# A change to a kernel

A Trainium2 kernel in raw Bass. Each change is traced through the code before it is run; then its result is given, and at the end why.

## The inputs

From the reference program:

~~~python
kernel_name = 'mk_conv_preact_d2_conv_nchw64_8ecc4f'
_drawn_inputs = setup_inputs
def setup_inputs(seed: int = 0):
    np.random.seed(seed)
    _w = jnp.asarray
    def _rec_inputs():
        import jax
        import jax.numpy as jnp
        _gk = jax.random.key(seed)
        x = -0.000125 + 0.9999 * jax.random.normal(jax.random.fold_in(_gk, 1), (8, 64, 256, 256), jnp.float32)
        return x
    x = _rec_inputs()
    def _L0_conv_setup():
        import jax, jax.numpy as jnp
        import numpy as np
        from jax import lax
        KERNEL = 3
        STRIDE = 1
        PADDING = 1
        DILATION = 1
        key = jax.random.key(seed)
        k1, k2, k3, k4, k5 = jax.random.split(key, 5)
        B, C, H, W = (8, 64, 256, 256)
        x = jax.random.normal(k1, (B, C, H, W), dtype=jnp.float32)
        depthwise_weights = jax.random.normal(k2, (C, 1, KERNEL, KERNEL), dtype=jnp.float32)
        pointwise_weights = jax.random.normal(k3, (C, C, 1, 1), dtype=jnp.float32)
        attention_weights = jax.random.normal(k4, (C, C), dtype=jnp.float32)
        global_attention_weight = jax.random.normal(k5, (C, C), dtype=jnp.float32)
        return {'x': x, 'depthwise_weights': depthwise_weights, 'pointwise_weights': pointwise_weights, 'attention_weights': attention_weights, 'global_attention_weight': global_attention_weight}
    _L0_conv_all = _L0_conv_setup()
    _L0_conv_in = {k: v for k, v in _L0_conv_all.items() if k in ('depthwise_weights', 'pointwise_weights', 'attention_weights', 'global_attention_weight', )}
    del _L0_conv_all
    def _L1_conv_setup():
        import jax, jax.numpy as jnp
        import numpy as np
        from jax import lax
        B, CIN, COUT, K, H, W = (32, 64, 64, 3, 160, 160)
        STRIDE, PAD = (1, 1)
        key = jax.random.key(seed)
        kx, kw = jax.random.split(key)
        x = jax.random.normal(kx, (B, CIN, H, W), dtype=jnp.float32)
        fan_in, fan_out = (CIN * K * K, COUT * K * K)
        std = float(np.sqrt(2.0 / (fan_in + fan_out)))
        w = jax.random.normal(kw, (COUT, CIN, K, K), dtype=jnp.float32) * std
        return {'x': x, 'w': w}
    _L1_conv_all = _L1_conv_setup()
    _L1_conv_in = {k: v for k, v in _L1_conv_all.items() if k in ('w', )}
    del _L1_conv_all
    return {
        "x": x,
        "L0_conv_depthwise_weights": _L0_conv_in["depthwise_weights"],
        "L0_conv_pointwise_weights": _L0_conv_in["pointwise_weights"],
        "L0_conv_attention_weights": _L0_conv_in["attention_weights"],
        "L0_conv_global_attention_weight": _L0_conv_in["global_attention_weight"],
        "L1_conv_w": _L1_conv_in["w"],
    }
def setup_inputs(seed=0):
    import zlib
    import numpy as np
    out = dict(_drawn_inputs(seed))
    spreads = {}
    factors = {}
    for name, (base, spread) in spreads.items():
        noise = np.random.default_rng([zlib.crc32(name.encode()), seed]).standard_normal(out[name].shape)
        drawn = base * np.exp(spread * noise) if base else spread * noise
        out[name] = jnp.asarray(drawn.astype(out[name].dtype))
    for name, factor in factors.items():
        out[name] = (out[name] * factor).astype(out[name].dtype)
    return out
~~~

## The kernel

This version passes the check below.

~~~python
from contextlib import ExitStack
import concourse.bass as bass
import numpy as np
from concourse import mybir
F32 = mybir.dt.float32
F16 = mybir.dt.float16
I16 = mybir.dt.int16
I32 = mybir.dt.int32
ALU = mybir.AluOpType
ACT = mybir.ActivationFunctionType
AX = mybir.AxisListType
RMAX = bass.bass_isa.ReduceOp.max
ds = bass.ds
C = 64
G = 4
RING = 41
LAG = 3
BEFORE = 35
SLOTS = 17
PIECES = 16
EPS = 1e-5
PACK = 1536.0
MAGIC = 12582912.0
XSCALE = 64.0
WEXP = 2.0 ** 14
class Chunk:
    def __init__(self, v, off):
        self.i = 4 * v + off
        self.par = off % 2
        self.q = off % 4
        self.half = 2 * v + off // 2
    def at(self, *numbers):
        return isinstance(self.i, int) and self.i in numbers
def conv_preact(nc, x, att, gatt, pwT, dw, w1T, w1n, ident, same_group, members, out):
    NB, _, H, W = x.shape
    NP = H // 2
    NC = NP // G
    NH = NC // 2
    HW = W // 2
    PW = W + 2
    HPW = HW + 2
    CE = G * W
    NPIECE = NC // PIECES if NC % PIECES == 0 else 1
    NPIECES = NC // NPIECE
    assert NC == 32
    xv = x.rearrange("b c (s r) w -> b r c s w", r=2)
    ov = out.rearrange("b c (s r) w -> b r c s w", r=2)
    def place(img, i):
        return (img * NC + i) % RING * CE
    def taken(img, ch):
        at = place(img, ch.i)
        first = 0 if ch.at(0) else 1
        if ch.at(NC - 1):
            return [(at + W, 1, G - 1)]
        after = place(img, ch.i + 1)
        if after == at + CE:
            return [(at + first * W, first, G + 1 - first)]
        return [(at + first * W, first, G - first), (after, G, 1)]
    def kept(ch):
        if ch.at(0):
            return [(0, 0, 1), (1, 1, G)]
        return [(G * ch.q + 1, 1, G - 1 if ch.at(NC - 1) else G)]
    def again(ch):
        return [(0, G, 1)] if ch.q == 3 and not ch.at(NC - 1) else []
    def packed(ch):
        return [(G * ch.q + 1, 1, G - 1)] + again(ch) if ch.q == 3 else kept(ch)
    def together(ch):
        return [(0, 0, G + 1)] if ch.at(0) else kept(ch) + again(ch)
    def buf(ch, j):
        return 2 * G - 1 if j == 0 else G * ch.par + j - 1
    ALL = NB * NC
    def parts_at(t):
        return range(NC, NC + 3) if t == 0 else range(NC + 3, NC + 5) if t == 1 else range(t + BEFORE, t + BEFORE + 1)
    AGGR_STEP, GROUP_STEP, SCALE_STEP = NC - 4, NC - 3, NC - 2
    with ExitStack() as ctx:
        def sb(name, shape, dt):
            return ctx.enter_context(nc.sbuf_tensor(name, shape, dt))
        def sem(name):
            return ctx.enter_context(nc.semaphore(name))
        psA = ctx.enter_context(nc.psum_tensor("psA", [128, 2, CE], F32))
        psB = ctx.enter_context(nc.psum_tensor("psB", [128, 2, CE // 2], F32))
        psL = ctx.enter_context(nc.psum_tensor("psL", [128, 2, CE // 2], F32))
        ring = sb("ring", [128, RING * CE], F32)
        xc = sb("xc", [128, G + 1, W], F32)
        xn = sb("xn", [128, 2 * G, PW], F16)
        xh = sb("xh", [128, SLOTS, PW], F16)
        xl = sb("xl", [128, SLOTS, PW], F16)
        sg = sb("sg", [128, 2 * G, PW], F16)
        pk = sb("pk", [128, SLOTS - 1, HPW], F16)
        rnd = sb("rnd", [128, G, HW], F32)
        W0 = sb("W0", [128, 2, 3, 4, C], F16)
        W1 = sb("W1", [128, 3, 3, C], F16)
        bnt = sb("bnt", [128, 2 * NC, 6], F32)
        colp = sb("colp", [128, 2, NC], F32)
        sums = sb("sums", [128, 2, 6], F32)
        coef = sb("coef", [128, 6], F32)
        counts = sb("counts", [128, 6], F32)
        parts6 = sb("parts6", [128, 2, 6], F32)
        MG = sb("MG", [128, 128], F32)
        grp = sb("grp", [128, 128], F32)
        member = sb("member", [128, 4], F32)
        small = sb("small", [C, 2, 4], F32)
        xflat = xc[:].rearrange("p a w -> p (a w)")
        W0f = xflat[:, 0:768].rearrange("p (d k m) -> p d k m", d=3, k=4)
        w0tf = sg[:].rearrange("p a w -> p (a w)").bitcast(F32)[:, 0:768]
        W0t = w0tf.rearrange("p (d k m) -> p d k m", d=3, k=4)
        rflat = ring[:, (RING - 1) * CE:RING * CE]
        w1m = rflat[:, 0:9 * C]
        dwt = rflat[:, 13 * C:13 * C + 9]
        attx, expd = (rflat[0:C, (9 + 2 * k) * C:(11 + 2 * k) * C].rearrange("p (a c) -> p a c", a=2)
                      for k in range(2))
        nflat = xn[:].rearrange("p a w -> p (a w)").bitcast(F32)
        pwt, idt, GT = (nflat[0:C, k * C:(k + 1) * C] for k in range(3))
        MT = nflat[:, 3 * C:4 * C]
        U2, soft = (nflat[0:C, k * C:(k + 2) * C].rearrange("p (a c) -> p a c", a=2) for k in (4, 6))
        GG = nflat[0:C, 8 * C:10 * C]
        w1t = pk[:].rearrange("p s w -> p (s w)")[:, 0:2 * 9 * C].bitcast(F32).rearrange("p (t c) -> p t c", t=9)
        w1s = xflat[:, 768:1056].bitcast(F16).rearrange("p (t c) -> p t c", t=9)
        wst = sb("wst", [128, 8], F32)
        aggr = sb("aggr", [128, 2], F32)
        aggr4 = sb("aggr4", [128, 2, 4], F32)
        st4 = sb("st4", [128, 3, 4], F32)
        st = sb("st", [128, 12], F32)
        columns = sb("columns", [128, 10], F32)
        magic, spare, early, mean0, rstd0, border, nmean_even, nmean_odd, osc, wmean = (columns[:, k:k + 1]
                                                                                        for k in range(10))
        nmean1 = (nmean_even, nmean_odd)
        att_in = sem("attention_in")
        w_in = sem("w_in")
        w1_in = sem("w1_in")
        piece_in = [sem(f"piece_in{p}") for p in range(NPIECES)]
        ld = [sem("ring_load_even"), sem("ring_load_odd")]
        stored = [sem("store_even"), sem("store_odd")]
        chain = sem("vector_chain")
        stats_chain = sem("stats_chain")
        pz = sem("pool_zeroed")
        exps = sem("exps")
        w1sign = sem("w1sign")
        prep_mm = sem("weight_matmuls")
        mt_rdy = sem("mt_ready")
        w0_blocks = sem("w0_blocks")
        abs_rdy = sem("abs_ready")
        amax_rdy = sem("amax_ready")
        scale_rdy = sem("scale_ready")
        w0_rdy = sem("w0_ready")
        amax_all = sem("amax_all")
        w_rdy = sem("weights_ready")
        gt_rdy = sem("gt_ready")
        u_rdy = sem("u_ready")
        gg_rdy = sem("gg_ready")
        bn_done = sem("bn_done")
        xc_rdy = sem("xc_ready")
        xn_rdy = sem("xhigh_plain_ready")
        xh_rdy = sem("xhigh_ready")
        xh_first = sem("xhigh_first_ready")
        xl_rdy = sem("xlow_ready")
        a_mm = sem("a_products")
        a_post = sem("a_added")
        straight_left = sem("straight_left_bank")
        cross_left = sem("crossing_left_bank")
        sign_left = sem("crossing_left_signs")
        bank_turns = sem("bank_turns")
        border_rdy = sem("border_ready")
        prep_done = sem("preparation_done")
        avg_rdy = sem("avg_ready")
        mean1_rdy = sem("mean1_ready")
        sg_rdy = sem("signs_ready")
        pk_rdy = sem("packed_ready")
        b_mm = sem("b_products")
        rnd_rdy = sem("rounded_ready")
        suma_rdy = sem("suma_ready")
        y_rdy = sem("y_ready")
        aggr_rdy = sem("aggr_ready")
        gath_rdy = sem("stats_gathered")
        var_rdy = sem("var_ready")
        sqrt_rdy = sem("sqrt_ready")
        LO, HI = (0, C), (C, 128)
        def ld_count(g):
            return (g - NC) // 2 + 1
        block = ctx.enter_context(nc.Block())
        @block.sync
        def _(sp):
            def load_chunk(g):
                img, i = divmod(g, NC)
                if g >= NC + 2:
                    sp.wait_ge(ld[g % 2], 32 * (ld_count(g) - 1))
                if g >= RING:
                    sp.wait_ge(stored[(g - RING) % 2], 32 * ((g - RING) // 2 + 1))
                elif g == RING - 1:
                    sp.wait_ge(prep_done, 1)
                    sp.wait_ge(w_rdy, 2)
                at = place(img, i)
                for r in range(2):
                    sp.dma_start(ring[64 * r:64 * r + 64, at:at + CE],
                                 xv[img, r, :, i * G:i * G + G, :]).then_inc(ld[g % 2], 16)
            def store_chunk(g):
                img, i = divmod(g, NC)
                sp.wait_ge(y_rdy, g + 1)
                if g >= 2:
                    sp.wait_ge(stored[g % 2], 32 * (g // 2))
                at = place(img, i)
                for r in range(2):
                    sp.dma_start(ov[img, r, :, i * G:i * G + G, :],
                                 ring[64 * r:64 * r + 64, at:at + CE]).then_inc(stored[g % 2], 16)
            for p in range(NPIECES):
                lo, hi = p * NPIECE, (p + 1) * NPIECE
                sp.dma_start(ring[0:64, lo * CE:hi * CE], xv[0, 0, :, lo * G:hi * G, :]).then_inc(piece_in[p], 16)
            sp.wait_ge(piece_in[NPIECES - 3], 32)
            for g in range(NC, RING):
                load_chunk(g)
            for t in range(ALL):
                if RING <= t + RING - LAG - 2 < ALL:
                    load_chunk(t + RING - LAG - 2)
                if t > LAG:
                    store_chunk(t - LAG - 1)
            for g in range(ALL - LAG - 1, ALL):
                store_chunk(g)
            for g in (ALL - 2, ALL - 1):
                sp.wait_ge(stored[g % 2], 32 * (g // 2 + 1))
        @block.gpsimd
        def _(pool):
            for k, src in enumerate((att, gatt)):
                nc.gpsimd.dma_start(attx[:, k, :], src).then_inc(att_in, 16)
            for dst, src in ((pwt, pwT), (idt, ident), (grp[:], same_group), (member[:], members), (dwt[0:C], dw),
                             (dwt[C:128], dw)):
                nc.gpsimd.dma_start(dst, src).then_inc(w_in, 16)
            for edge in (0, PW - 1):
                nc.gpsimd.memset(xh[:, :, edge:edge + 1], 0.0).then_inc(pz, 1)
                nc.gpsimd.memset(xl[:, :, edge:edge + 1], 0.0).then_inc(pz, 1)
            nc.gpsimd.memset(magic[:], MAGIC).then_inc(pz, 1)
            for k, count in enumerate((1, W, H // 2, H // 2, 1, 1)):
                nc.gpsimd.memset(counts[:, k:k + 1], count).then_inc(pz, 1)
            pool.wait_ge(piece_in[1], 32)
            for dst, src in ((w1t[0:C], w1T), (w1t[C:128], w1T), (w1m[0:C, :], w1n), (w1m[C:128, :], w1n)):
                nc.gpsimd.dma_start(dst, src).then_inc(w1_in, 16)
            pool.wait_ge(amax_rdy, 1)
            nc.gpsimd.partition_all_reduce(wst[:, 1:2], wst[:, 0:1], 128, RMAX).then_inc(amax_all, 1)
            pool.wait_ge(w0_rdy, 2)
            nc.gpsimd.tensor_tensor(W0[:, 1], W0t, W0[:, 0], ALU.subtract).then_inc(w_rdy, 1)
            pool.wait_ge(w_rdy, 2)
            for edge in (0, PW - 1):
                nc.gpsimd.memset(sg[:, :, edge:edge + 1], 0.0).then_inc(pz, 1)
                nc.gpsimd.memset(xn[:, :, edge:edge + 1], 0.0).then_inc(pz, 1)
            def low_part(img, ch):
                n = img * NC + ch.i
                pool.wait_ge(xn_rdy, n + 1)
                for slot, j, rows in kept(ch) + again(ch):
                    k = buf(ch, j)
                    ins = nc.gpsimd.tensor_tensor(xl[:, slot:slot + rows, 1:W + 1], xc[:, j:j + rows],
                                                  xn[:, k:k + rows, 1:W + 1], ALU.subtract)
                ins.then_inc(xl_rdy, 1)
            def image(img):
                for i in range(4):
                    low_part(img, Chunk(0, i))
                with pool.Fori(1, NC // 4 - 1) as v:
                    for q in range(4):
                        low_part(img, Chunk(v, q))
                for i in range(NC - 4, NC):
                    low_part(img, Chunk(0, i))
            image(0)
            with pool.Fori(0, NB - 1) as b:
                image(b + 1)
        @block.scalar
        def _(act):
            def load_pieces(first, end):
                for p in range(first, end):
                    lo, hi = p * NPIECE, (p + 1) * NPIECE
                    nc.scalar.dma_start(ring[64:128, lo * CE:hi * CE],
                                        xv[0, 1, :, lo * G:hi * G, :]).then_inc(piece_in[p], 16)
            load_pieces(0, 6)
            for k in range(2):
                act.wait_ge(chain, 4)
                nc.scalar.activation(expd[:, k, :], attx[:, k, :], ACT.Exp, bias=small[:, k, 1:2],
                                     accum_out=small[:, k, 2:3]).then_inc(exps, 1)
            load_pieces(6, 10)
            act.wait_ge(w1_in, 16 * 4)
            nc.scalar.activation(w1s, w1t, ACT.Sign).then_inc(w1sign, 1)
            act.wait_ge(exps, 2)
            nc.scalar.activation(early[0:C, :], small[:, 1, 2:3], ACT.Sqrt)
            act.wait_ge(w1sign, 1)
            for (p0, p1), rows in ((LO, (1, 0, 2)), (HI, (2, 1, 0))):
                for k, dy in enumerate(rows):
                    ins = nc.scalar.activation(W1[p0:p1, :, k, :], w1s[p0:p1, 3 * dy:3 * dy + 3, :], ACT.Copy)
            ins.then_inc(w_rdy, 1)
            load_pieces(10, 12)
            act.wait_ge(mt_rdy, 1)
            for (p0, p1), rows in ((LO, (2, 1, 1, 0)), (HI, (1, 0, 2, 1))):
                for k, dy in enumerate(rows):
                    for dx in range(3):
                        ins = nc.scalar.activation(W0f[p0:p1, dx, k, :], MT[p0:p1, :], ACT.Copy,
                                                   scale=dwt[p0:p1, 3 * dy + dx:3 * dy + dx + 1])
                if p0 == 0:
                    load_pieces(12, 14)
            ins.then_inc(w0_blocks, 1)
            act.wait_ge(w0_blocks, 1)
            nc.scalar.activation(W0t, W0f, ACT.Abs).then_inc(abs_rdy, 1)
            load_pieces(14, NPIECES)
            act.wait_ge(scale_rdy, 1)
            nc.scalar.activation(W0t, W0f, ACT.Copy, scale=wst[:, 5:6]).then_inc(w0_rdy, 1)
            nc.scalar.activation(W0[:, 0], W0f, ACT.Copy, scale=wst[:, 5:6]).then_inc(w0_rdy, 1)
            act.wait_ge(pz, 15)
            def high_part(img, ch):
                n = img * NC + ch.i
                act.wait_ge(xc_rdy, n + 1)
                if n == 0:
                    nc.scalar.activation(xh[C:128, 0:G + 1, 1:W + 1], xc[0:C], ACT.Copy).then_inc(xh_rdy, 1)
                    return
                if n >= 2:
                    act.wait_ge(a_mm, n - 1)
                    act.wait_ge(xl_rdy, n - 1)
                for slot, j, rows in kept(ch):
                    k = buf(ch, j)
                    ins = nc.scalar.activation(xn[:, k:k + rows, 1:W + 1], xc[:, j:j + rows], ACT.Copy)
                ins.then_inc(xn_rdy, 1)
                for (i0, i1), (o0, o1) in ((LO, HI), (HI, LO)):
                    for slot, j, rows in together(ch):
                        ins = nc.scalar.activation(xh[o0:o1, slot:slot + rows, 1:W + 1], xc[i0:i1, j:j + rows],
                                                   ACT.Copy)
                ins.then_inc(xh_rdy, 1)
            def signs(img, ch):
                n = img * NC + ch.i
                if ch.at(0):
                    act.wait_ge(mean1_rdy, img + 1)
                act.wait_ge(a_post, n + 1 if ch.at(NC - 1) else n + 2)
                if n > 0:
                    act.wait_ge(pk_rdy, n if ch.at(1) else n - 1)
                pieces = taken(img, ch)
                if ch.at(0):
                    at, _, rows = pieces[0]
                    pieces = [(at, 0, 1), (at + W, 1, rows - 1)] + pieces[1:]
                for at, j, rows in pieces:
                    k = buf(ch, j)
                    ins = nc.scalar.activation(sg[:, k:k + rows, 1:W + 1], ring[:, at:at + rows * W], ACT.Sign,
                                               bias=nmean1[img % 2][:, 0:1])
                ins.then_inc(sg_rdy, 1)
            def round_b(img, ch):
                n = img * NC + ch.i
                act.wait_ge(b_mm, n + 1)
                if n >= 1:
                    act.wait_ge(y_rdy, n)
                nc.scalar.activation(rnd[:], psB[:, ch.par], ACT.Identity, bias=magic[:, 0:1],
                                     scale=1.0 / PACK).then_inc(rnd_rdy, 1)
            def square_root(img):
                act.wait_ge(var_rdy, img + 1)
                nc.scalar.activation(st[:, 6:7], st[:, 5:6], ACT.Sqrt).then_inc(sqrt_rdy, 1)
            def high_of(g):
                high_part(g // NC, Chunk(0, g % NC))
            def signs_of(g):
                signs(g // NC, Chunk(0, g % NC))
            def round_of(g):
                round_b(g // NC, Chunk(0, g % NC))
            square_root(0)
            high_of(0)
            for t in range(ALL):
                if t + 1 < ALL:
                    high_of(t + 1)
                if t + 1 >= LAG:
                    signs_of(t + 1 - LAG)
                if t >= LAG:
                    round_of(t - LAG)
                if t % NC == GROUP_STEP and t // NC + 1 < NB:
                    square_root(t // NC + 1)
            for g in range(ALL + 1 - LAG, ALL):
                signs_of(g)
            for g in range(ALL - LAG, ALL):
                round_of(g)
        @block.tensor
        def _(pe):
            pe.wait_ge(w_in, 16 * 6)
            pe.wait_ge(gt_rdy, 1)
            pe.matmul(psL[0:C, 0, 0:C], soft[:, 1, :], idt, start=True, stop=True)
            pe.matmul(psB[0:C, 0, 0:C], pwt, soft[:, 0, :], start=True, stop=True).then_inc(prep_mm, 1)
            pe.wait_ge(u_rdy, 1)
            pe.matmul(psB[:, 1, 0:C], U2.rearrange("p a c -> p (a c)"), GT, start=True,
                      stop=True).then_inc(prep_mm, 1)
            pe.matmul(psL[0:C, 1, 0:2 * C], soft[:, 1, :], grp[0:C, :], start=True, stop=True).then_inc(prep_mm, 1)
            pe.wait_ge(gg_rdy, 1)
            pe.matmul(psL[:, 0, 0:2 * C], U2.rearrange("p a c -> p (a c)"), GG, start=True,
                      stop=True).then_inc(prep_mm, 1)
            def mean_average(img):
                if img > 0:
                    pe.wait_ge(y_rdy, img * NC - LAG - 1)
                pe.wait_ge(border_rdy, img + 1)
                pe.matmul(psL[:, 1, 0:1], MG[:], border, start=True, stop=True).then_inc(avg_rdy, 1)
            def gather_stats(img):
                if img > 0:
                    pe.wait_ge(y_rdy, (img - 1) * NC + GROUP_STEP - LAG - 1)
                pe.wait_ge(aggr_rdy, img + 1)
                pe.matmul(psL[:, 0, 0:8], grp[:], aggr4[:].rearrange("p a k -> p (a k)"), start=True,
                          stop=True).then_inc(gath_rdy, 1)
            def columns(ch, first, pairs, width):
                slot = G * ch.q + first
                return [(slot if slot >= 0 else SLOTS - 2, pairs, 0, pairs * width)]
            def sign_columns(ch, first):
                slot = (G * ch.q + first) % (SLOTS - 1)
                cut = min(G, SLOTS - 1 - slot)
                out = [(slot, cut, 0, cut * HW)]
                if cut < G:
                    out.append((0, G - cut, cut * HW, G * HW))
                return out
            def above_of(ch, g):
                if ch.at(0) and g == 0:
                    return [(0, 1, W, 2 * W)]
                return columns(ch, 2 * g - 1, 2, W)
            def below_of(ch, g):
                below = columns(ch, 2 * g + 1, 2, W)
                if ch.at(NC - 1) and g == 1:
                    return [(below[0][0], 1, 0, W)]
                return below
            def piece(out0, src0, bank, weights, src, places, width, start, stop):
                for k, (slot, rows, c0, c1) in enumerate(places):
                    mm = pe.matmul(bank[out0:out0 + C, c0:c1], weights[src0:src0 + C, :],
                                   src[src0:src0 + C, slot:slot + rows, width[0]:width[0] + width[1]],
                                   start=start and k == 0, stop=stop and k + 1 == len(places))
                return mm
            def pair(cross, bank, src, dx, width, low, high, start, stop):
                piece(0, C if cross else 0, bank, low[0], src, low[1], (dx, width), start, stop)
                return piece(C, 0 if cross else C, bank, high[0], src, high[1], (dx, width), start, stop)
            def own(ch, g, part, dx, cross, start, stop=False):
                high = part < 2
                src = xh if high else xl
                at = columns(ch, 2 * g, 2, W)
                blk = 0 if high else 2
                wt = W0[:, part % 2, dx]
                return pair(cross, psA[:, ch.par, 2 * W * g:2 * W * g + 2 * W], src, dx, W,
                            (wt[:, blk, :], at), (wt[:, blk + 1, :], at), start, stop)
            def beside(ch, g, part, dx, stop=False):
                bank = psA[:, ch.par, 2 * W * g:2 * W * g + 2 * W]
                wt = W0[:, part % 2, dx]
                if part < 2:
                    return pair(False, bank, xh, dx, W, (wt[:, 3, :], above_of(ch, g)),
                                (wt[:, 2, :], below_of(ch, g)), False, stop)
                return pair(True, bank, xl, dx, W, (wt[:, 1, :], above_of(ch, g)),
                            (wt[:, 0, :], below_of(ch, g)), False, stop)
            def sign_own(ch, dx, cross, start, stop=False):
                at = sign_columns(ch, 0)
                return pair(cross, psB[:, ch.par], pk, dx, HW, (W1[:, dx, 0, :], at), (W1[:, dx, 1, :], at),
                            start, stop)
            def sign_beside(ch, dx):
                above = sign_columns(ch, -1)
                if ch.at(0):
                    above = [(0, G - 1, HW, G * HW)]
                below = sign_columns(ch, 1)
                if ch.at(NC - 1):
                    below = [(below[0][0], G - 1, 0, (G - 1) * HW)]
                return pair(True, psB[:, ch.par], pk, dx, HW, (W1[:, dx, 2, :], above), (W1[:, dx, 2, :], below),
                            False, False)
            def turn(count):
                if not isinstance(count, int):
                    pe.sem_inc(bank_turns, 1)
            def bank_free(sem, count):
                pe.wait_ge(sem, count)
                turn(count)
            def beside_plain(ch, dx):
                k = G * ch.par
                below = (k + 2, 2, 0, 2 * W) if not ch.at(NC - 1) else (k + 2, 1, 0, W)
                return pair(True, psA[:, ch.par, 2 * W:4 * W], xn, dx, W, (W0[:, 0, dx, 1, :], [(k, 2, 0, 2 * W)]),
                            (W0[:, 0, dx, 0, :], [below]), False, False)
            def beside_plain_first(ch, dx):
                k = G * ch.par
                return pair(True, psA[:, ch.par, 2 * W:3 * W], xn, dx, W, (W0[:, 0, dx, 1, :], [(k, 1, 0, W)]),
                            (W0[:, 0, dx, 0, :], [(k + 2, 1, 0, W)]), False, False)
            def beside_second(ch, dx):
                bank = psA[:, ch.par, 3 * W:4 * W]
                wt = W0[:, 0, dx]
                mm = piece(0, 0, bank, wt[:, 3, :], xh, columns(ch, 2, 1, W), (dx, W), False, False)
                if not ch.at(NC - 1):
                    mm = piece(C, C, bank, wt[:, 2, :], xh, columns(ch, 4, 1, W), (dx, W), False, False)
                return mm
            def straight_layer0(img, a, j, split=False):
                n = img * NC + a.i
                g, i = divmod(j, 15)
                if j == 12:
                    pe.wait_ge(xl_rdy, n + 1)
                    turn(n)
                if j == 15:
                    bank_free(cross_left, n + 1)
                i += 1 if g == 1 and i >= 6 else 0
                last = g == 1 and i == 14
                if i < 6:
                    mm = own(a, g, i // 3, i % 3, False, j == 0)
                elif split and g == 1 and i == 7:
                    mm = beside_second(a, 1)
                elif i < 12:
                    mm = beside(a, g, i % 6 // 3, i % 3)
                else:
                    mm = own(a, g, 2, i % 3, False, False, last)
                if j == 14:
                    mm.then_inc(straight_left, 1)
                if last:
                    mm.then_inc(a_mm, 1)
            def crossing_layer0(img, a, j, split=False):
                n = img * NC + a.i
                moved = 2 if split else 1
                g, i = (1, j) if j < 12 + moved else (0, j - 12 - moved)
                if g == 0 and i == 0:
                    bank_free(straight_left, n + 1)
                if j == 6:
                    pe.wait_ge(xl_rdy, n + 1)
                    turn(n)
                if g == 1 and i == 12:
                    mm = beside_plain(a, 0)
                elif g == 1 and i == 13:
                    mm = beside_plain_first(a, 1)
                elif i < 6:
                    mm = own(a, g, i // 3, i % 3, True, j == 0)
                elif i < 9:
                    mm = own(a, g, 2, i % 3, True, False)
                else:
                    mm = beside(a, g, 2, i % 3, g == 0 and i == 11)
                if j == 11 + moved:
                    mm.then_inc(cross_left, 1)
            def straight_signs(img, u, j):
                if j == 0:
                    bank_free(sign_left, img * NC + u.i + 1)
                mm = sign_own(u, j, False, False, j == 2)
                if j == 2:
                    mm.then_inc(b_mm, 1)
            def crossing_signs(img, u, j):
                n = img * NC + u.i
                if j == 0:
                    pe.wait_ge(pk_rdy, n + 1)
                    if not (isinstance(n, int) and n < 2):
                        pe.wait_ge(suma_rdy, n - 1)
                    turn(n)
                if j < 3:
                    mm = sign_own(u, j, True, j == 0)
                else:
                    mm = sign_beside(u, j - 3)
                if j == 5:
                    mm.then_inc(sign_left, 1)
            def layer0_begins(img, a):
                n = img * NC + a.i
                pe.wait_ge(xh_rdy, n + 1)
                if isinstance(n, int) and n == 0:
                    pe.wait_ge(xh_first, 1)
                if not (isinstance(n, int) and n < 2):
                    pe.wait_ge(a_post, n - 1)
                turn(n)
            def step_alone(img, a, between=None):
                layer0_begins(img, a)
                for k in range(29):
                    if k < 13:
                        crossing_layer0(img, a, k)
                    elif k >= 17:
                        crossing_layer0(img, a, k - 4)
                    straight_layer0(img, a, k)
                    if between is not None and k == 10:
                        between()
            def step_one(img, a, img1, u, between=None):
                layer0_begins(img, a)
                for k in range(32):
                    if k < 14:
                        crossing_layer0(img, a, k, True)
                    elif k < 20:
                        crossing_signs(img1, u, k - 14)
                    else:
                        crossing_layer0(img, a, k - 6, True)
                    if k < 21:
                        straight_layer0(img, a, k, True)
                    elif k < 24:
                        straight_signs(img1, u, k - 21)
                    else:
                        straight_layer0(img, a, k - 3, True)
                    if between is not None and k == 10:
                        between()
            def step_signs(img, u):
                for k in range(6):
                    crossing_signs(img, u, k)
                for k in range(3):
                    straight_signs(img, u, k)
            gather_stats(0)
            pe.wait_ge(w_rdy, 2)
            pe.wait_ge(pz, 15)
            def step(img, a, between=None):
                if img == 0 and a < LAG:
                    step_alone(img, Chunk(0, a), between)
                elif a < LAG:
                    step_one(img, Chunk(0, a), img - 1, Chunk(0, a + NC - LAG), between)
                else:
                    step_one(img, Chunk(0, a), img, Chunk(0, a - LAG), between)
            def image(img, first):
                for i in range(4 * first):
                    step(img, i, (lambda: mean_average(img)) if i == 0 else None)
                with pe.Fori(first, NC // 4 - 1) as v:
                    for q in range(4):
                        step_one(img, Chunk(v, q), img, Chunk(v, q - LAG))
                for i in range(NC - 4, NC):
                    step(img, i, (lambda: gather_stats(img + 1)) if i == GROUP_STEP and img + 1 < NB else None)
            image(0, 2)
            for img in range(1, NB):
                image(img, 1)
            for i in range(NC - LAG, NC):
                step_signs(NB - 1, Chunk(0, i))
        @block.vector
        def _(dve):
            done = [0]
            def link(ins):
                done[0] += 1
                ins.then_inc(chain, 1)
                dve.wait_ge(chain, done[0])
            def bn_tuples(src, s):
                for g in range(CE // 512):
                    ins = nc.vector.bn_stats(bnt[:, ds(2 * s + g, 1), :].rearrange("p a s -> p (a s)"),
                                             src[:, 512 * g:512 * g + 512])
                return ins
            def edge_columns(at, rows):
                return ring[:, at:at + rows * W].rearrange("p (s w) -> p w s", s=rows)[:, 0:W:W - 1, :]
            def take_borders(img, i):
                at = place(img, i)
                ins = None
                if img > 0:
                    ins = nc.vector.reduce_sum(colp[:, :, i], edge_columns(at, G), AX.X)
                for edge, (p0, p1), lo in ((0, LO, at), (NC - 1, HI, at + CE - W)):
                    if i == edge:
                        nc.vector.reduce_sum(sums[p0:p1, img % 2, 1:2], ring[p0:p1, lo:lo + W], AX.X)
                        ins = nc.vector.tensor_copy(sums[p0:p1, img % 2, 4:6], ring[p0:p1, lo:lo + W:W - 1])
                return ins
            def stats_piece(p):
                lo, hi = p * NPIECE, (p + 1) * NPIECE
                dve.wait_ge(piece_in[p], 32)
                for i in range(lo, hi):
                    at = place(0, i)
                    ins = bn_tuples(ring[:, at:at + CE], i)
                    ins = take_borders(0, i) or ins
                return ins
            stats_piece(0)
            dve.wait_ge(att_in, 16 * 2)
            for k in range(2):
                link(nc.vector.reduce_max(small[:, k, 0:1], attx[:, k, :], AX.X))
                link(nc.vector.tensor_scalar(small[:, k, 1:2], small[:, k, 0:1], -1.0, None, ALU.mult))
            stats_piece(1)
            stats_piece(2)
            dve.wait_ge(exps, 2)
            for k in range(2):
                link(nc.vector.reciprocal(small[:, k, 3:4], small[:, k, 2:3]))
                ins = nc.vector.tensor_scalar(soft[:, k, :], expd[:, k, :], small[:, k, 3:4], None, ALU.mult)
            ins.then_inc(gt_rdy, 1)
            stats_piece(3)
            stats_piece(4)
            dve.wait_ge(prep_mm, 1)
            nc.vector.tensor_copy(GT, psL[0:C, 0, 0:C])
            nc.vector.tensor_copy(U2[:, 0, :], psB[0:C, 0, 0:C])
            nc.vector.tensor_copy(U2[:, 1, :], psB[0:C, 0, 0:C]).then_inc(u_rdy, 1)
            stats_piece(5)
            dve.wait_ge(prep_mm, 2)
            nc.vector.tensor_copy(MT, psB[:, 1, 0:C]).then_inc(mt_rdy, 1)
            stats_piece(6)
            dve.wait_ge(w1_in, 16 * 4)
            link(nc.vector.tensor_scalar(w1m, w1m, 1.0, -1.0, ALU.min, ALU.max))
            link(nc.vector.scalar_tensor_tensor(out=w1m, in0=w1m, scalar=-1.0, in1=w1m, op0=ALU.mult,
                                                op1=ALU.max, accum_out=wst[:, 6:7]))
            nc.vector.tensor_scalar(wmean[:], wst[:, 6:7], 1.0 / (9 * C), None, ALU.mult)
            dve.wait_ge(prep_mm, 3)
            nc.vector.tensor_copy(GG, psL[0:C, 1, 0:2 * C]).then_inc(gg_rdy, 1)
            taps = dwt.rearrange("p (y x) -> p x y", y=3)
            link(nc.vector.reduce_sum(parts6[:, 0, 0:3], taps, AX.X))
            for (p0, p1), y in ((LO, 2), (HI, 0)):
                nc.vector.reduce_sum(parts6[p0:p1, 0, 3:4], dwt[p0:p1, 3 * y:3 * y + 3], AX.X)
                for k, dx in ((4, 2), (5, 0)):
                    nc.vector.tensor_copy(coef[p0:p1, k:k + 1], dwt[p0:p1, 3 * y + dx:3 * y + dx + 1])
            link(nc.vector.reduce_sum(parts6[:, 0, 4:5], parts6[:, 0, 0:3], AX.X))
            nc.vector.tensor_scalar(coef[:, 0:1], parts6[:, 0, 4:5], float(H // 2 * W), None, ALU.mult)
            nc.vector.tensor_scalar(coef[:, 1:2], parts6[:, 0, 3:4], -1.0, None, ALU.mult)
            for k, dx in ((2, 2), (3, 0)):
                ins = nc.vector.tensor_scalar(coef[:, k:k + 1], parts6[:, 0, dx:dx + 1], -1.0, None, ALU.mult)
            ins.then_inc(prep_done, 1)
            stats_piece(7)
            dve.wait_ge(prep_mm, 4)
            nc.vector.tensor_copy(MG[:], psL[:, 0, 0:2 * C])
            for p in range(8, 11):
                stats_piece(p)
            dve.wait_ge(abs_rdy, 1)
            nc.vector.reduce_max(wst[:, 0:1], w0tf, AX.X).then_inc(amax_rdy, 1)
            stats_piece(11)
            stats_piece(12)
            dve.wait_ge(amax_all, 1)
            link(nc.vector.tensor_scalar(wst[:, 2:3], wst[:, 1:2], 1e-30, None, ALU.max))
            link(nc.vector.tensor_scalar(wst[:, 3:4].bitcast(I32), wst[:, 2:3].bitcast(I32), 0x7F800000, None,
                                         ALU.bitwise_and))
            link(nc.vector.reciprocal(wst[:, 4:5], wst[:, 3:4]))
            nc.vector.tensor_scalar(wst[:, 5:6], wst[:, 4:5], WEXP, None, ALU.mult).then_inc(scale_rdy, 1)
            nc.vector.tensor_scalar(osc[:], wst[:, 3:4], 1.0 / (WEXP * XSCALE), None, ALU.mult)
            for p in range(13, NPIECES):
                ins = stats_piece(p)
            class Steps:
                def __init__(self, sem, each, img, k=0):
                    self.sem, self.count = sem, img * each + k
                def link(self, ins):
                    self.count = self.count + 1
                    ins.then_inc(self.sem, 1)
                    dve.wait_ge(self.sem, self.count)
            STATS_STEPS = 10
            def take_part(g):
                img, i = divmod(g, NC)
                dve.wait_ge(ld[g % 2], 32 * ld_count(g))
                at = place(img, i)
                bn_tuples(ring[:, at:at + CE], i)
                take_borders(img, i).then_inc(bn_done, 1)
            def stats_parts(img):
                steps = Steps(stats_chain, STATS_STEPS, img)
                if img > 0:
                    dve.wait_ge(bn_done, img * NC)
                nc.vector.memset(spare[:], 0.0)
                steps.link(nc.vector.bn_aggr(aggr[:], bnt[:].rearrange("p n s -> p (n s)")))
                nc.vector.tensor_scalar(aggr4[:, 0, :], member[:], aggr[:, 0:1], None, ALU.mult)
                nc.vector.tensor_scalar(aggr4[:, 1, :], member[:], aggr[:, 1:2], None,
                                        ALU.mult).then_inc(aggr_rdy, 1)
                nc.vector.tensor_copy(sums[:, img % 2, 0:1], aggr[:, 0:1])
                nc.vector.reduce_sum(sums[:, img % 2, 2:4], colp[:] if img > 0 else edge_columns(0, H // 2), AX.X)
            def stats_of_group(img):
                dve.wait_ge(gath_rdy, img + 1)
                steps = Steps(stats_chain, STATS_STEPS, img, 1)
                nc.vector.reduce_sum(st[:, 3:4], psL[:, 0, 4:8], AX.X)
                steps.link(nc.vector.reduce_sum(st[:, 2:3], psL[:, 0, 0:4], AX.X))
                steps.link(nc.vector.tensor_scalar(st4[:, 0, :], psL[:, 0, 0:4], 4.0, st[:, 2:3], ALU.mult,
                                                   ALU.subtract))
                steps.link(nc.vector.scalar_tensor_tensor(out=st4[:, 1, :], in0=st4[:, 0, :], scalar=0.25,
                                                          in1=st4[:, 0, :], op0=ALU.mult, op1=ALU.mult,
                                                          accum_out=st[:, 4:5]))
                nc.vector.tensor_scalar(st[:, 5:6], st[:, 4:5], st[:, 3:4], EPS, ALU.add,
                                        ALU.add).then_inc(var_rdy, 1)
            def scale_of_group(img):
                steps = Steps(stats_chain, STATS_STEPS, img, 4)
                dve.wait_ge(xc_rdy, img * NC)
                steps.link(nc.vector.tensor_copy(mean0[:], st[:, 2:3]))
                dve.wait_ge(sqrt_rdy, img + 1)
                steps.link(nc.vector.reciprocal(st[:, 7:8], st[:, 6:7]))
                steps.link(nc.vector.scalar_tensor_tensor(out=st[:, 9:10], in0=st[:, 5:6], scalar=st[:, 7:8],
                                                          in1=st[:, 7:8], op0=ALU.mult, op1=ALU.mult))
                steps.link(nc.vector.tensor_scalar(st[:, 10:11], st[:, 9:10], -0.5 * XSCALE, 1.5 * XSCALE, ALU.mult,
                                                   ALU.add))
                steps.link(nc.vector.tensor_tensor(rstd0[:], st[:, 10:11], st[:, 7:8], ALU.mult))
            def border_of_group(img):
                steps = Steps(stats_chain, STATS_STEPS, img, 9)
                steps.link(nc.vector.scalar_tensor_tensor(out=parts6[:, 0, :], in0=counts[:], scalar=mean0[:, 0:1],
                                                          in1=sums[:, img % 2, :], op0=ALU.mult, op1=ALU.subtract))
                nc.vector.scalar_tensor_tensor(out=parts6[:, 1, :], in0=parts6[:, 0, :], scalar=rstd0[:, 0:1],
                                               in1=coef[:], op0=ALU.mult, op1=ALU.mult,
                                               accum_out=border).then_inc(border_rdy, 1)
            def mean_of_x1(img):
                dve.wait_ge(avg_rdy, img + 1)
                nc.vector.tensor_scalar(nmean1[img % 2], psL[:, 1, 0:1], 4.0 / (2 * H * W * XSCALE), mean0[:, 0:1],
                                        ALU.mult, ALU.subtract).then_inc(mean1_rdy, 1)
                dve.wait_ge(mean1_rdy, img + 1)
            def normalise(img, ch):
                n = img * NC + ch.i
                if n > 0:
                    dve.wait_ge(xh_rdy, n)
                    dve.wait_ge(xl_rdy, n)
                for at, j, rows in taken(img, ch):
                    ins = nc.vector.tensor_scalar(xc[:, j:j + rows], ring[:, at:at + rows * W], mean0[:, 0:1],
                                                  rstd0[:, 0:1], ALU.subtract, ALU.mult)
                ins.then_inc(xc_rdy, 1)
            def add_layer0(img, ch):
                dve.wait_ge(a_mm, img * NC + ch.i + 1)
                at = place(img, ch.i)
                here = ring[:, at:at + CE]
                nc.vector.scalar_tensor_tensor(out=here, in0=psA[:, ch.par, :], scalar=osc[:, 0:1], in1=here,
                                               op0=ALU.mult, op1=ALU.add).then_inc(a_post, 1)
            def pack(img, ch):
                n = img * NC + ch.i
                if n >= 3:
                    dve.wait_ge(b_mm, n - 2)
                dve.wait_ge(sg_rdy, n + 1)
                for slot, j, rows in packed(ch):
                    k = buf(ch, j)
                    ins = nc.vector.scalar_tensor_tensor(out=pk[:, slot:slot + rows], in0=sg[:, k:k + rows, HW:PW],
                                                         scalar=PACK, in1=sg[:, k:k + rows, 0:HPW], op0=ALU.mult,
                                                         op1=ALU.add)
                ins.then_inc(pk_rdy, 1)
            def halves(img, ch):
                at = place(img, ch.i)
                here = ring[:, at:at + CE].rearrange("p (s w) -> p s w", s=G)
                return (here, rnd[:].bitcast(I16)[:, :, 0:2 * HW:2],
                        psL[:, ch.par, 0:G * HW].rearrange("p (s w) -> p s w", s=G))
            def add_left(img, ch):
                n = img * NC + ch.i
                here, right, left = halves(img, ch)
                if n > 0:
                    dve.wait_ge(y_rdy, n)
                dve.wait_ge(rnd_rdy, n + 1)
                nc.vector.scalar_tensor_tensor(out=left, in0=right, scalar=-PACK,
                                               in1=psB[:, ch.par, 0:G * HW].rearrange("p (s w) -> p s w", s=G),
                                               op0=ALU.mult, op1=ALU.add).then_inc(suma_rdy, 1)
                dve.wait_ge(suma_rdy, n + 1)
                nc.vector.scalar_tensor_tensor(out=here[:, :, 0:HW], in0=left, scalar=wmean[:, 0:1],
                                               in1=here[:, :, 0:HW], op0=ALU.mult, op1=ALU.add)
            def add_right(img, ch):
                here, right, left = halves(img, ch)
                nc.vector.scalar_tensor_tensor(out=here[:, :, HW:W], in0=right, scalar=wmean[:, 0:1],
                                               in1=here[:, :, HW:W], op0=ALU.mult,
                                               op1=ALU.add).then_inc(y_rdy, 1)
            def of(g):
                return g // NC, Chunk(0, g % NC)
            link(ins)
            stats_parts(0)
            stats_of_group(0)
            scale_of_group(0)
            dve.wait_ge(w_rdy, 2)
            normalise(*of(0))
            dve.wait_ge(xc_rdy, 1)
            nc.vector.tensor_copy(xn[:, 2 * G - 1:2 * G, 1:W + 1], xc[:, 0:1])
            nc.vector.tensor_copy(xn[:, 0:G, 1:W + 1], xc[:, 1:G + 1]).then_inc(xn_rdy, 1)
            nc.vector.tensor_copy(xh[0:C, 0:G + 1, 1:W + 1], xc[C:128]).then_inc(xh_first, 1)
            border_of_group(0)
            dve.wait_ge(xh_first, 1)
            normalise(*of(1))
            for t in range(ALL):
                img, a = divmod(t, NC)
                if t > 0:
                    add_layer0(*of(t - 1))
                if t > LAG:
                    add_left(*of(t - LAG - 1))
                for g in parts_at(t):
                    if g < ALL:
                        take_part(g)
                if t > LAG:
                    add_right(*of(t - LAG - 1))
                if a == 0:
                    mean_of_x1(img)
                if t + 1 >= LAG:
                    pack(*of(t + 1 - LAG))
                if img + 1 < NB:
                    if a == AGGR_STEP:
                        stats_parts(img + 1)
                    elif a == GROUP_STEP:
                        stats_of_group(img + 1)
                    elif a == SCALE_STEP:
                        scale_of_group(img + 1)
                        border_of_group(img + 1)
                if t + 2 < ALL:
                    normalise(*of(t + 2))
            add_layer0(*of(ALL - 1))
            add_left(*of(ALL - LAG - 1))
            add_right(*of(ALL - LAG - 1))
            for g in range(ALL + 1 - LAG, ALL):
                pack(*of(g))
            for g in range(ALL - LAG, ALL):
                add_left(*of(g))
                add_right(*of(g))
def kernel(x, L0_conv_depthwise_weights, L0_conv_pointwise_weights, L0_conv_attention_weights,
           L0_conv_global_attention_weight, L1_conv_w):
    import concourse.bacc as bacc
    from concourse.bass_utils import run_bass_kernel_spmd
    w1 = np.asarray(L1_conv_w)
    pair = (np.arange(128) % C) // 2
    arrays = {
        "x": x,
        "att": L0_conv_attention_weights,
        "gatt": L0_conv_global_attention_weight,
        "pwT": np.asarray(L0_conv_pointwise_weights)[:, :, 0, 0].T,
        "dw": np.asarray(L0_conv_depthwise_weights).reshape(C, 9),
        "w1T": w1.transpose(1, 2, 3, 0).reshape(C, 9, C),
        "w1n": w1.reshape(C, 9 * C),
        "ident": np.eye(C, dtype=np.float32),
        "same_group": 0.25 * (pair[:, None] == pair[None, :]).astype(np.float32),
        "members": np.eye(4, dtype=np.float32)[2 * (np.arange(128) // C) + np.arange(128) % 2],
    }
    arrays = {f"in_{k}": np.ascontiguousarray(v) for k, v in arrays.items()}
    nc = bacc.Bacc("TRN2", target_bir_lowering=False, num_devices=1)
    args = [nc.dram_tensor(k, v.shape, F32, kind="ExternalInput").ap() for k, v in arrays.items()]
    out = nc.dram_tensor("out_y", arrays["in_x"].shape, F32, kind="ExternalOutput").ap()
    conv_preact(nc, *args, out)
    r = run_bass_kernel_spmd(nc, [arrays], core_ids=[0])
    return r.results[0]["out_y"]
~~~

## The check

Each version is built for the chip and then run in the instruction-level simulator with its race detector on. The run must end, and the outputs must be finite and agree with the reference within bounds. A version can fail by a data race, a semaphore race, a deadlock, NaN or inf, wrong values, a read of memory that it has not written, or a refusal by the build. The simulator fills memory that was never written with NaN and refuses most reads of bytes that still belong to an earlier tile.

## Change 1, to the kernel above

~~~diff
--- before.py
+++ after.py
@@ -177,6 +177,10 @@
         LO, HI = (0, C), (C, 128)
         def ld_count(g):
             return (g - NC) // 2 + 1
+        def rounded(n):
+            if n in (ALL - 3, ALL - 1):
+                return xflat[:, 0:G * HW].rearrange("p (s w) -> p s w", s=G)
+            return rnd[:]
         block = ctx.enter_context(nc.Block())
         @block.sync
         def _(sp):
@@ -199,7 +203,7 @@
                 if g >= 2:
                     sp.wait_ge(stored[g % 2], 32 * (g // 2))
                 at = place(img, i)
-                for r in range(2):
+                for r in range(1 if g == ALL - 1 else 2):
                     sp.dma_start(ov[img, r, :, i * G:i * G + G, :],
                                  ring[64 * r:64 * r + 64, at:at + CE]).then_inc(stored[g % 2], 16)
             for p in range(NPIECES):
@@ -336,9 +340,13 @@
             def round_b(img, ch):
                 n = img * NC + ch.i
                 act.wait_ge(b_mm, n + 1)
-                if n >= 1:
+                if n == ALL - 3:
+                    act.wait_ge(xl_rdy, ALL)
+                elif n >= ALL - 2:
+                    act.wait_ge(y_rdy, n - 1)
+                elif n >= 1:
                     act.wait_ge(y_rdy, n)
-                nc.scalar.activation(rnd[:], psB[:, ch.par], ACT.Identity, bias=magic[:, 0:1],
+                nc.scalar.activation(rounded(n), psB[:, ch.par], ACT.Identity, bias=magic[:, 0:1],
                                      scale=1.0 / PACK).then_inc(rnd_rdy, 1)
             def square_root(img):
                 act.wait_ge(var_rdy, img + 1)
@@ -364,6 +372,10 @@
                 signs_of(g)
             for g in range(ALL - LAG, ALL):
                 round_of(g)
+            act.wait_ge(y_rdy, ALL)
+            last = place(NB - 1, NC - 1)
+            nc.scalar.dma_start(ov[NB - 1, 1, :, (NC - 1) * G:NC * G, :],
+                                ring[64:128, last:last + CE]).then_inc(stored[(ALL - 1) % 2], 16)
         @block.tensor
         def _(pe):
             pe.wait_ge(w_in, 16 * 6)
@@ -590,8 +602,15 @@
             image(0, 2)
             for img in range(1, NB):
                 image(img, 1)
-            for i in range(NC - LAG, NC):
-                step_signs(NB - 1, Chunk(0, i))
+            step_signs(NB - 1, Chunk(0, NC - 3))
+            for k in range(6):
+                crossing_signs(NB - 1, Chunk(0, NC - 2), k)
+            for k in range(6):
+                if k < 3:
+                    straight_signs(NB - 1, Chunk(0, NC - 2), k)
+                crossing_signs(NB - 1, Chunk(0, NC - 1), k)
+            for k in range(3):
+                straight_signs(NB - 1, Chunk(0, NC - 1), k)
         @block.vector
         def _(dve):
             done = [0]
@@ -771,8 +790,9 @@
                 ins.then_inc(pk_rdy, 1)
             def halves(img, ch):
                 at = place(img, ch.i)
+                rnd = rounded(img * NC + ch.i)
                 here = ring[:, at:at + CE].rearrange("p (s w) -> p s w", s=G)
-                return (here, rnd[:].bitcast(I16)[:, :, 0:2 * HW:2],
+                return (here, rnd.bitcast(I16)[:, :, 0:2 * HW:2],
                         psL[:, ch.par, 0:G * HW].rearrange("p (s w) -> p s w", s=G))
             def add_left(img, ch):
                 n = img * NC + ch.i
@@ -833,9 +853,9 @@
                     normalise(*of(t + 2))
             add_layer0(*of(ALL - 1))
             add_left(*of(ALL - LAG - 1))
+            pack(*of(ALL - 2))
             add_right(*of(ALL - LAG - 1))
-            for g in range(ALL + 1 - LAG, ALL):
-                pack(*of(g))
+            pack(*of(ALL - 1))
             for g in range(ALL - LAG, ALL):
                 add_left(*of(g))
                 add_right(*of(g))
~~~

### Trace

1. Hunks in order.
- `rounded(n)` is new: chunks 253 and 255 (ALL = 8*32 = 256) use `xflat[:, 0:512]`, which lies in `xc`; all others use `rnd`.
- `store_chunk`: for g = 255 only r = 0 leaves from `sp`, on `stored[1]`.
- `round_b`: the waits change for n = 253, 254 and 255, and the destination becomes `rounded(n)`.
- Act tail: waits `y_rdy` 256, then a DMA of ring partitions 64:128 into `ov[7, 1]`, incrementing `stored[1]`.
- PE tail: signs 253 alone, crossing 254, straight 254 interleaved with crossing 255, straight 255 (`psB`, `sign_left`, `b_mm`).
- `halves` reads `rounded(...)`.
- DVE tail: `pack` 254 moves between `add_left` and `add_right` of 252; `pack` 255 follows.

2. Are the shapes and views legal? `xflat` is [128, 5*256 = 1280] fp32. The slice of 512 becomes [128, 4, 128], the shape of `rnd`. Its I16 view is [128, 4, 256], cut by `0:256:2` to 128 columns. Inside `halves` the local name `rnd` shadows the tensor, but `rounded` reads the outer `rnd`. The writer of each view is `nc.scalar.activation(rounded(n), ...)`, and `add_left` waits `rnd_rdy` n+1, so the bytes are written under the same view before they are read.

3. Can round 253 overwrite `xc` while someone still needs it? The last contents are chunk 255's.
- Pool reads them in `low_part`; `act.wait_ge(xl_rdy, ALL)` covers that.
- Act's own `xh` copies come after `xn_rdy`, so `xl_rdy` does not cover them. Round 253 also waits `b_mm` 254, which PE posts after `layer0_begins` for 255 waited `xh_rdy` 256, so they are complete.
- DVE writes `xc` last in `normalise(255)`, before `xc_rdy` 256, which Act awaited in `high_part`.

The borrowed bytes are free.

4. Who still reads each rounding buffer when it is rewritten? Round 254 writes `rnd`, last used by 252, and waits `y_rdy` 253, posted by `add_right(252)`. Round 255 writes the `xc` part used by 253 and waits `y_rdy` 254, posted by `add_right(253)`. Round 253 needs no `rnd` wait because it writes elsewhere. All three reuses are ordered.

5. Do PSUM banks collide? Each `psB[:, par]` is 512 fp32, one bank.
- Round 253 reads bank 1; DVE may meanwhile run `add_left(252)` on bank 0. The previous DVE reader of bank 1, chunk 251, is done, since crossing 253 waited `suma_rdy` 252.
- PE starts crossing 254 in bank 0 after `suma_rdy` 253, so the reads of 252 have ended.
- Round 254 reads bank 0, `add_left(253)` bank 1.
- Crossing 255 writes bank 1 after `suma_rdy` 254, which follows round 253 and the first add of 253.
- Round 255 waits `y_rdy` 254, so DVE has left bank 1; `add_left(254)` uses bank 0.

`psL` is touched only by DVE here. No pair shares a bank.

6. PE interleave. Tail trips: crossing 254 k = 0..5 posts `sign_left` 255. Then straight 254 k = 0 waits `sign_left` 255, and crossing 255 k = 0 waits `pk_rdy` 256 and `suma_rdy` 254. Straight 254 k = 1 and 2 follow, the last posting `b_mm` 255. Then crossing 255 k = 3..5 post `sign_left` 256, and straight 255 waits for it. Interleaved matmuls from different row halves go to banks 0 and 1, never to one bank. The start flag of crossing 255 clears bits of bank 1 only, so bank 0's group keeps its sums. `turn(n)` does nothing with integer counts.

7. Deadlock? Does `suma_rdy` 254 need `b_mm` 255? `add_left(253)` needs `rnd_rdy` 254, hence `b_mm` 254, `xl_rdy` 256 and, on DVE, `y_rdy` 253. None needs `b_mm` 255. Before it DVE runs `pack(254)`, needing `sg_rdy` 255. Act's queue ahead of that sign is `round_of(252)`, with `b_mm` 253 and `y_rdy` 252, both available before the moved `pack`. `signs(254)` then waits `a_post` 256 and `pk_rdy` 253, already posted. `pack(255)` waits `b_mm` 253 and `sg_rdy` 256; `signs(255)` waits `pk_rdy` 254, from `pack(253)` in trip 255. The chain runs through.

8. Does the moved `pack` overwrite live `pk` rows? `pack(254)` writes slots 9..12 after `b_mm` 252; `pack(255)` writes 13..15 after `b_mm` 253. Those waits are unchanged. The move does not alter the data of `add_right`, which reads `rnd` and `ring`.

9. Act's store, as data. `y_rdy` 256 comes from `add_right(255)`, after every ring write of that chunk on DVE. The destination rows are disjoint from `sp`'s r = 0. `sp` ends with `stored[1]` >= 32*128 = 4096: 128 odd stores at 32 each, the last made of 16 from each queue. The total balances.

10. The count of `stored[1]` in between. Before store 255, `sp` runs `sp.wait_ge(stored[g % 2], 32 * (g // 2))`, i.e. 32*127 = 4064, meaning odd stores 1 to 253 have landed. Is Act's increment of 16 held behind that wait? Act waits only `y_rdy` 256. What DVE waits on says nothing about store 253: its last loads reused slots of stores up to 255 - 41 = 214, and no wait in the tail touches `stored`.

11. Follow one schedule. Store 253 is issued after `y_rdy` 254 and `stored[1]` >= 4032. Its halves are still moving when chunks 254 and 255 finish. Act issues its DMA on `y_rdy` 256. If that posts 16 and one half of 253 posts 16, `stored[1]` = 4032 + 32 = 4064, and `sp`'s wait passes with the other half of 253 outstanding. The Trainium skill's page on DMA warns of exactly this: two DMAs in flight sharing one semaphore can fill each other's counts, and issuing engines give no order between DMAs. Formerly only `sp` incremented `stored[1]`, each odd store issued after the wait for the previous one, so the wait had one possible set of increments. Would the data suffer? No: store 255 reads other bytes, and 4096 still needs everything. The fault is in the semaphore alone.

12. Weighing. Buffers, banks, accumulation groups and wait chains all close. What remains is `stored[1]`: Act's increment is unordered with `sp`'s wait for 4064, which different increments can meet. The missing order exists on every schedule, though a bad meeting depends on timing, and a detector that looks only at the times taken could let it by. The forecast is a semaphore race report around the last odd store.

Verdict before the run: it fails with a semaphore race (chance of passing: 22 in 100).

### Result

The version failed with a semaphore race.

~~~text
SemaphoreRace: Activation (I-5429) increments semaphore 122:store_odd from 4064 to 4080 and is not ordered after SP (I-1824)'s wait for it >= 3456, which can be met by SP (I-1816) (incremented it to 3440), SP (I-1817) (incremented it to 3456) and also by SP (I-1817) (incremented it to 3456) and this update: on hardware the wait may pass after either.
~~~

## Trying a fix

Steps 10 and 11 found this: Activation's `store_odd` increment, here 4064 to 4080, is unordered with SP's waits. The named wait, 3456 = 32 * 108, already precedes store 217. The half store needs its own semaphore, and SP's final odd count must become 4080.

~~~diff
--- before.py
+++ after.py
@@ -132,4 +132,5 @@
         ld = [sem("ring_load_even"), sem("ring_load_odd")]
         stored = [sem("store_even"), sem("store_odd")]
+        last_stored = sem("store_last_half")
         chain = sem("vector_chain")
         stats_chain = sem("stats_chain")
@@ -220,6 +221,7 @@
             for g in range(ALL - LAG - 1, ALL):
                 store_chunk(g)
-            for g in (ALL - 2, ALL - 1):
-                sp.wait_ge(stored[g % 2], 32 * (g // 2 + 1))
+            sp.wait_ge(stored[(ALL - 2) % 2], 32 * (ALL // 2))
+            sp.wait_ge(stored[(ALL - 1) % 2], 32 * (ALL // 2) - 16)
+            sp.wait_ge(last_stored, 16)
         @block.gpsimd
         def _(pool):
@@ -376,5 +378,5 @@
             last = place(NB - 1, NC - 1)
             nc.scalar.dma_start(ov[NB - 1, 1, :, (NC - 1) * G:NC * G, :],
-                                ring[64:128, last:last + CE]).then_inc(stored[(ALL - 1) % 2], 16)
+                                ring[64:128, last:last + CE]).then_inc(last_stored, 16)
         @block.tensor
         def _(pe):
~~~

Only SP now increments `store_odd`, each odd store after the wait for the previous one, so every wait has a single set of increments. The final counts are 4096 even, 127 * 32 + 16 = 4080 odd, and 16 on the new semaphore; a wrong one would deadlock. One more semaphore should fit. The main remaining risk is a second fault in the borrowed `xc` bytes or the reordered tail, where the wait chains appear closed. Chance of passing: 88 in 100.

The patched version passed the check.

The run confirms the new semaphore and its counts; the patched version was not run on a chip. It cures the fault and keeps the store on Activation's queue. "unordered with SP's waits" is too wide: the load of chunk 254 follows SP's wait for 3424, and `y_rdy` 256 follows that load, so Activation's increment comes after every increment that the odd waits up to 3424 count. "needs its own semaphore" is also false: an Activation wait for 4064 would order it too. "a wrong one would deadlock" holds only for a count set too high.

## Why change 1 failed

An increment that a wait does not count is safe if ordered after the wait, or after the increments counted; the message refuses one ordered after neither. The DMA page warns of two in-flight DMAs sharing a semaphore. Before the change each odd store followed SP's wait for the previous one.

By the code, a chip run would lose no data: the late waits gate only stores of disjoint bytes, and 4096 needs every increment.

The trace in hindsight. The forecast was right, and steps 10 and 11 decided it. Step 12 places the report too narrowly, "around the last odd store". The increment is that store's, but the wait named is store 217's. Step 11's meeting at 4064 is a later case of the same fault. Recounted, 4032, 4064 and 4096 hold, as do the bank, `pk` and wait-chain counts. Step 6's "never to one bank" holds only between straight 254 and crossing 255: the two pieces of each `pair` come from different row halves and write one bank, on partitions 0-63 and 64-127, as they did before the change. The result settles step 12's doubt whether the detector would see the missing order. The patched version keeps the borrowed `xc` buffer, the interleave and the moved `pack`, so the simulator accepts them together.

To carry over. When part of a DMA stream moves to another queue but keeps its semaphore, check the new increment against every wait on that semaphore that does not count it, starting from the last wait the new queue provably follows: it has to come after the wait or after the increments that the wait counts. A final total that balances does not show this.
